# A change to a kernel

A Trainium2 kernel in raw Bass. Each change is traced through the code before it is run; then its result is given, and at the end why.

## The inputs

From the reference program:

~~~python
kernel_name = 'mk_gnn_resnorm_d4_gnn_r16_52c12a'
~~~

The reference program's inputs, by name, type and shape:

~~~text
x: float32 [6250, 32]
src: int32 [200000]
dst: int32 [200000]
edge_attr_16: float32 [200000, 16]
edge_attr_2: float32 [200000, 2]
edge_attr_32: float32 [200000, 32]
L0_gnn_eps: float32 [1]
L1_gnn_beta: float32 [1]
L2_gnn_weight: float32 [25, 32, 32]
L2_gnn_root_weight: float32 [32, 32]
L2_gnn_bias: float32 [32]
L3_gnn_edge_W: float32 [5, 16, 8]
L3_gnn_edge_b: float32 [5, 8]
L3_gnn_pre_W: float32 [5, 4, 24, 8]
L3_gnn_pre_b: float32 [5, 4, 8]
L3_gnn_post_W: float32 [5, 4, 32, 8]
L3_gnn_post_b: float32 [5, 4, 8]
L3_gnn_lin_W: float32 [5, 32, 32]
L3_gnn_lin_b: float32 [5, 32]
~~~

## The kernel

This version passes the check below. Parts that the changes do not touch are left out, as marked.

~~~python
from contextlib import ExitStack
import concourse.bass as bass
from concourse import mybir
F32 = mybir.dt.float32
I32 = mybir.dt.int32
BF16 = mybir.dt.bfloat16
F16 = mybir.dt.float16
F32R = mybir.dt.float32r
ALU = mybir.AluOpType
ACT = mybir.ActivationFunctionType
AXX = mybir.AxisListType.X
NN = 6250
NC = 49
NP = 128 * NC
E = 200000
J = 1568
NE = 128 * J
C = 56
NCH = J // C
H = 14
NG = J // H
GR = 7
NGR = NC // GR
PH = 13
GROUPS = ((0, 13), (13, 12), (25, 12), (37, 12))
PG = len(GROUPS)
KP = 24
# ... lines 28 to 35 stand in the diff
KP0 = 22
# ... lines 37 to 50 stand in the diff
R2 = 8
TURN0 = 2
TURN_T = (8, 20)
TURN_S = (26, 38)
KW = 7 * 32
def turn(k, n):
    return k - 2 if k >= 3 else max(b for b in range(n) if b % 3 == k) - n + 1
class Chain:
    def __init__(self, sem):
        self.sem, self.n = sem, 0
    def up(self, instruction):
        self.n += 1
        return self.n
class Named:
    def __init__(self, make, tag, names, ended=()):
        self.sems, self.base = {}, {}
        free = list(ended)
        for n in names.split():
            self.sems[n], self.base[n] = free.pop(0) if free else (make(f"{tag}_{n}"), 0)
    def __getitem__(self, name):
        return self.sems[name]
    def at(self, name, value):
        return self.sems[name], self.base[name] + value
    def over(self, **ended):
        return [(self.sems[n], self.base[n] + v) for n, v in ended.items()]
def program(nc, x, src, dst, ea16, ea2, ea32, eps, beta, w2, root2, bias2,
            eW, eb, pW, pb, poW, pob, lW, lb, out):
    ctx = ExitStack()
    with ctx:
        ctx.enter_context(nc.allow_non_contiguous_dma(reason="small weights, flags and index rows"))
        def sem(name):
            return ctx.enter_context(nc.semaphore(name))
        def dram(name, shape, dt=F32):
            return nc.dram_tensor(name, shape, dt, kind="Internal").ap()
        def sb(st, name, shape, dt=F32):
            return st.enter_context(nc.sbuf_tensor(name, shape, dt))
        U = {"src": dram("U_src", [NE, 1], I32), "dst": dram("U_dst", [NE, 1], I32),
             "a2": dram("U_a2", [NE, 2]), "a16": dram("U_a16", [NE, 16]), "a32": dram("U_a32", [NE, 32])}
        R = dram("R", [NE, 52])
        KT = dram("KT", [NG, 128, H], BF16)
        KG = dram("KG", [J, 128], F16)
        AT = dram("AT", [16 * J, 128])
        T0 = dram("T0", [NP, 32])
        T1 = dram("T1", [NP, 33])
        NH = dram("NH", [NP, 32])
        Y = dram("Y", [NP, 25 * 32])
        TQ = dram("TQ", [NP, 32])
        S0 = dram("S0", [NE + NP, 32])
        W0 = dram("W0", [NE + 16, 32])
        W1 = dram("W1", [NE + 16, 34])
        W3 = dram("W3", [NE + 16, 64])
        ps = [ctx.enter_context(nc.psum_tensor(f"ps{i}", [128, 512], F32)) for i in range(4)]
        psv = ctx.enter_context(nc.psum_tensor("psv", [128, 2048], F32))
        ps += [psv[:, 512 * i:512 * i + 512] for i in range(4)]
        ident = sb(ctx, "ident", [128, 128])
        slt = sb(ctx, "slt", [128, 128])
        iot = sb(ctx, "iot", [128, 128], BF16)
        ioti = sb(ctx, "ioti", [128, 128], I32)
        iotp = sb(ctx, "iotp", [128, 1])
        iotpi = sb(ctx, "iotpi", [128, 1], I32)
        nodei = sb(ctx, "nodei", [128, NC], I32)
        nodef = sb(ctx, "nodef", [128, NC])
        RX = sb(ctx, "RX", [128, NC, 32])
        zer = RX[:, 0:32, :].rearrange("p a b -> p (a b)")
        padi = sb(ctx, "padi", [64, 11], I32)
        X = sb(ctx, "X", [128, NC, 32])
        cnt = sb(ctx, "cnt", [128, NC])
        first = sb(ctx, "first", [128, NC])
        lastq = sb(ctx, "lastq", [128, NC], I32)
        startq = sb(ctx, "startq", [128, NC], I32)
        srcs = sb(ctx, "srcs", [128, J], I32)
        m01 = sb(ctx, "m01", [128, J])
        mneg = sb(ctx, "mneg", [128, J])
        pe = sb(ctx, "pe", [128, 4])
        feq = sb(ctx, "feq", [128, 1], I32)
        k0i = sb(ctx, "k0i", [128, 1], I32)
        cs = sb(ctx, "cnts", [128, NC])
        contT = sb(ctx, "contT", [64, 128])
        wT = sb(ctx, "wT", [64, 128])
        bcol = sb(ctx, "bcol", [128, 2])
# ... lines 131 to 345 left out
        z3 = Named(sem, "l3", "g0 g1 g2 e ob oh red ne add scan lay o0 o1 kb0 kb1 tq out qn parts pk mm eev mr z zt zts "
                              "nmm masks xc xt xts pq",
                   z1.over(g0=16 * (C - KP) * 14, g1=16 * (C - KP) * 14, starts=16 * NC, root=2, tab=2, hat=1,
                           tabd=16, hatd=16, sl=16 * NCH, lays=NCH, fm=NCH, filled=NCH, score=2 * NCH, ev=NCH, em=NCH,
                           av=NCH, spread=NCH, prod=NCH, scan=2 * NCH, lay=3 * NCH, o0=16 * 14, o1=16 * 14, lastT=2,
                           fa=1, fea=1, fb=1, feb=1, carry=2, carryT=2, kb0=8 * NB1 * NCH, kb1=8 * NB1 * NCH, ob=PG * NB1 * NCH,
                           oh=PG * NB1 * NCH, ne=2 * NCH, pk=KP * NCH, red=RED0 + KP * NCH, parts=1))
# ... lines 353 to 980 left out
        def layer0_s(e):
            def widen(m, g):
                if m == NB0 * NCH:
                    return
                e.wait_ge(z0["ob"], PG * m + g + 1)
                if g == 0 and m >= 2:
                    e.wait_ge(z0["pk"], SB0 * (m - 1))
                e.copy(OH0[m % 2][:, g, :], OB0[g % 2]).then_inc(z0["oh"], 1)
# ... lines 989 to 1003 left out
            for g in range(PG):
                widen(0, g)
            for c in range(NCH):
                widen(NB0 * c + 1, 0)
                if c:
                    relu(c - 1)
                for g in range(1, PG):
                    widen(NB0 * c + 1, g)
# ... lines 1012 to 1014 left out
                for g in range(PG):
                    widen(NB0 * c + 2, g)
# ... lines 1017 to 1020 left out
        def layer0_v(e, vc):
# ... lines 1022 to 1075 left out
            for c in range(NCH):
                for k in range(KP0):
                    take(c, k)
                    one_hots(NB0 * c + k // SB0 + 1, SPREAD0[k % SB0])
# ... lines 1080 to 1137 left out
        def layer1_sp(e):
            def keys(m):
                if m >= NB1 * NCH:
                    return
                j = C * (m // NB1) + C - KP + SB1 * (m % NB1)
# ... lines 1143 to 1164 left out
            for c in range(NCH):
                keys(NB1 * c + 2)
                if c:
                    store(c - 1)
                keys(NB1 * c + 3)
                if c + 1 < NCH:
                    start_load(c + 1)
                keys(NB1 * c + 4)
# ... lines 1173 to 1178 left out
        def layer1_t(e):
            def pick(i, r):
                if r % KPH == 0:
                    e.wait_ge(z1["ne"], i * 4 + r // KPH + 1)
                if r % SB1 == 0:
                    e.wait_ge(z1["oh"], i * 2 * NB1 * PG + PG * (r // SB1 + 1))
# ... lines 1185 to 1212 left out
        def products2_t(e, g):
            xt = XT2[g % 2]
            e.wait_ge(z1["sq"], NGR + g + 1)
            if g:
                e.wait_ge(*z2.at("xts", 2 * g))
            for c in range(GR):
                x_ = e.transpose(ps[c // 4][0:32, 128 * (c % 4):128 * (c % 4) + 128], X[:, GR * g + c, :], ident[:, :])
                if c in (3, GR - 1):
                    x_.then_inc(z2["xt"], 1)
            for c in range(GR):
                if c in (0, 4):
                    e.wait_ge(*z2.at("xts", 2 * g + 1 + c // 4))
                for h in range(2):
                    n = 2 * (GR * g + c) + h
                    if n >= 4:
                        e.wait_ge(*z2.at("evs", n - 3))
                    e.matmul(ps[2 + n % 4][:, 0:400], xt[:, 128 * c:128 * c + 128],
                             w2s[:, :, :].rearrange("i k o -> i (k o)")[:, 400 * h:400 * h + 400],
                             start=True, stop=True).then_inc(z2["mm"], 1)
            if g:
                e.wait_ge(*z2.at("rx", g))
            for c in range(GR):
                x_ = e.matmul(ps[6][:, 32 * c:32 * c + 32], xt[:, 128 * c:128 * c + 128], rt[:, :], start=True, stop=True)
            x_.then_inc(z2["rmm"], 1)
        def products2_s(e, g):
            for h in range(2):
                w = (4, 3)[h]
                e.wait_ge(*z2.at("xt", 2 * g + h + 1))
                if g >= 2 and h == 0:
                    e.wait_ge(*z2.at("rmm", g - 1))
                e.copy(XT2[g % 2][:, 512 * h:512 * h + 128 * w], ps[h][0:32, 0:128 * w]).then_inc(z2["xts"], 1)
            for c in range(GR):
                q = GR * g + c
                for h in range(2):
                    n = 2 * q + h
                    e.wait_ge(*z2.at("mm", n + 1))
                    if q >= 4 and h == 0:
                        e.wait_ge(*z2.at(f"y{q % 4}", 16 * (q // 4)))
                    e.copy(Yb[q % 4][:, 400 * h:400 * h + 400], ps[2 + n % 4][:, 0:400]).then_inc(z2["evs"], 1)
        def root2_v(e, g):
            c0 = GR * g
            e.wait_ge(*z2.at("rmm", g + 1))
            e.tensor_tensor(RX[:, c0:c0 + GR, :], ps[6][:, 0:32 * GR].rearrange("p (a b) -> p a b", b=32),
                            bb[:, None, :].to_broadcast([128, GR, 32]), ALU.add).then_inc(z2["rx"], 1)
        def layer1_s(e):
            def widen(m, g):
                if m == NB1 * NCH:
                    return
                e.wait_ge(z1["ob"], PG * m + g + 1)
                if g == 0 and m >= 2:
                    e.wait_ge(z1["pk"], SB1 * (m - 1))
                e.copy(OH1[m % 2][:, g, :], OB1[g % 2]).then_inc(z1["oh"], 1)
            def exps(c):
                s = c % 2
                e.wait_ge(z1["score"], 2 * c + 1)
                e.activation(V1[:, 32, 1:C + 1], ev[:, :], ACT.Exp).then_inc(z1["ev"], 1)
                e.wait_ge(z1["score"], 2 * c + 2)
                e.activation(av[:, 0, :], av[:, 0, :], ACT.Exp).then_inc(z1["em"], 1)
                if c >= 2:
                    e.wait_ge(z1[f"o{s}"], 16 * (c // 2))
                e.copy(O1[s][:, :, 33], M1[:, 1 + c * C:1 + c * C + C]).then_inc(z1["lay"], 1)
            def spread(c):
                e.wait_ge(z1["av"], c + 1)
                e.copy(MA[:, :, 1:C + 1], av[:, 1, None, :].to_broadcast([128, 33, C])).then_inc(z1["spread"], 1)
            def lay(c):
                for f0, f1 in ((0, 17), (17, 33)):
                    e.wait_ge(z1["scan"], 2 * c + (2 if f0 else 1))
                    e.copy(O1[c % 2][:, :, f0:f1], OF1[:, f0:f1, 1:C + 1].rearrange("p f j -> p j f")).then_inc(z1["lay"], 1)
            e.wait_ge(z1["root"], 1)
            e.activation(st[:, 0, :], st[:, 0, :], ACT.Sqrt).then_inc(z1["root"], 1)
            weights3_s(e)
            for g in range(PG):
                widen(0, g)
            for c in range(NCH):
                widen(NB1 * c + 1, 0)
                widen(NB1 * c + 1, 1)
                if c:
                    exps(c - 1)
                widen(NB1 * c + 1, 2)
                if c:
# ... lines 1293 to 1303 stand in the diff
                e.copy(MF[:, :, 1:C + 1], m01[:, None, c * C:c * C + C].to_broadcast([128, 32, C])).then_inc(z1["fm"], 1)
                for g in range(PG):
                    widen(NB1 * c + 3, g)
            exps(NCH - 1)
            spread(NCH - 1)
            lay(NCH - 1)
            e.wait_ge(z1["fa"], 1)
            e.activation(fe[:, 0, :], fe[:, 0, :], ACT.Exp).then_inc(z1["fea"], 1)
            e.wait_ge(z1["fb"], 1)
            e.activation(fe[:, 5, :], fe[:, 5, :], ACT.Exp).then_inc(z1["feb"], 1)
            e.wait_ge(z1["ma"], 1)
            e.activation(fs[:, 2:4], fs[:, 2:4], ACT.Exp).then_inc(z1["mea"], 1)
            for g in range(NGR):
                layernorm_s(e, GR * g, GR * g + GR, NGR + g)
                if g:
                    products2_s(e, g - 1)
            products2_s(e, NGR - 1)
        def layer1_v(e, vc):
            flat1 = psv[:, 0:33 * (C + 1)]
            MFf, MAf, OFf = (t_[:, :, :].rearrange("p f j -> p (f j)") for t_ in (MF, MA, OF1))
            def one_hots(m, groups):
                if m == NB1 * NCH or not groups:
                    return
                if groups[0] == 0:
                    e.wait_ge(z1[f"kb{m % 2}"], 16 * (m // 2 + 1))
                for g in groups:
                    if PG * m + g >= 2:
                        e.wait_ge(z1["oh"], PG * m + g - 1)
                    e.tensor_scalar(OB1[g % 2], KB1[m % 2][:, :], ramp[:, g:g + 1], None, ALU.is_equal).then_inc(z1["ob"], 1)
            def others(c, half):
                j0 = c * C + C - KP + KPH * half
                if c:
                    e.wait_ge(z1["pk"], KP * (c - 1) + KPH * (half + 1))
                e.tensor_tensor(OT1[:, KPH * half:KPH * (half + 1), :], hpb[:, j0:j0 + KPH, None].to_broadcast([128, KPH, PH]),
                                iot[:, None, 0:PH].to_broadcast([128, KPH, PH]), ALU.not_equal).then_inc(z1["ne"], 1)
            def take(c, k):
                if k == 0 and c >= 2:
                    e.wait_ge(z1["prod"], c - 1)
                e.wait_ge(z1["pk"], KP * c + k + 1)
                e.tensor_reduce(G1[c % 2][:, C - KP + k, 0:33],
                                ps[k % 3][:, 0:F1 * PH].rearrange("p (h f) -> p f h", f=F1)[:, 0:33, :],
                                AXX, ALU.max).then_inc(z1["red"], 1)
            def fill(c):
                e.wait_ge(z1["lays"], c + 1)
                if c:
                    e.wait_ge(z1["scan"], 2 * c)
                    vc.up(e.tensor_copy(V1[:, :, 0], OF1[:, :, C]).then_inc(vec, 1))
                    e.wait_ge(vec, vc.n)
                    b_ = vc.up(e.tensor_copy(V1[:, 0:32, 0], K1[:, :]).then_inc(vec, 1))
                else:
                    vc.up(e.memset(MF[:, :, 0], 0.0).then_inc(vec, 1))
                    vc.up(e.memset(V1[:, :, 0], 0.0).then_inc(vec, 1))
                    e.wait_ge(z1["k0"], 16)
                    b_ = vc.up(e.tensor_copy(V1[:, 0:32, 1], K0[:, :]).then_inc(vec, 1))
                e.wait_ge(vec, b_)
                e.wait_ge(z1["fm"], c + 1)
                e.tensor_tensor_scan(flat1[:, 0:32 * (C + 1)], MFf, flat1[:, 0:32 * (C + 1)], 0.0,
                                     ALU.mult, ALU.add).then_inc(z1["filled"], 1)
                e.wait_ge(z1["filled"], c + 1)
                b_ = vc.up(e.tensor_copy(K1[:, :], V1[:, 0:32, C]).then_inc(vec, 1))
                e.wait_ge(vec, b_)
                if c:
                    b_ = vc.up(e.tensor_copy(V1[:, 0:32, 0], OF1[:, 0:32, C]).then_inc(vec, 1))
                    e.wait_ge(vec, b_)
                else:
                    b_ = vc.up(e.memset(V1[:, 0:32, 0], 0.0).then_inc(vec, 1))
                    e.wait_ge(vec, b_)
            def chunk(c):
                s, j0 = c % 2, c * C
                sums = V1[:, 0:32, 1:C + 1].rearrange("p f j -> p j f")
                e.wait_ge(z1["red"], RED0 + KP * (c + 1))
                e.wait_ge(z1[f"g{s}"], 16 * (C - KP) * (c // 2 + 1))
                if c:
                    e.wait_ge(z1["lay"], 3 * c)
                a = vc.up(e.tensor_tensor(P1, G1[s][:, :, 0:32], sums, ALU.mult).then_inc(vec, 1))
                yield
                e.wait_ge(vec, a)
                a = vc.up(e.tensor_reduce(ev[:, :], P1, AXX, ALU.add).then_inc(vec, 1))
                yield
                e.wait_ge(vec, a)
# ... lines 1384 to 1444 left out
            for c in range(NCH):
                steps = chunk(c - 1) if c else iter(())
                for k in range(KP):
                    take(c, k)
                    one_hots(NB1 * c + k // SB1 + 1, SPREAD1[k % SB1])
# ... lines 1450 to 1815 left out
        def layer3_t(e):
# ... lines 1817 to 1882 left out
            for l in range(5):
# ... lines 1884 to 1886 left out
                with nc.Fori(l * NCH, (l + 1) * NCH, engines=[e.engine], hint_back_edge=True,
                             head_slot={e.engine: 0}) as i:
                    for k in range(KP):
                        pick(i, k)
                        if k in MIX:
                            mix(l, i, MIX.index(k))
# ... lines 1893 to 1978 left out
        def layer3_v(e, vc):
# ... lines 1980 to 2100 left out
            for l in range(5):
                for c in range(NCH):
                    i = l * NCH + c
                    for k in range(KP):
                        r = KP * i + k
                        take(r)
                        one_hots(r // SB + 1, SPREAD[k % SB])
# ... lines 2108 to 2250 left out
~~~

## The check

Each version is built for the chip and then run in the instruction-level simulator with its race detector on. The run must end, and the outputs must be finite and agree with the reference within bounds. A version can fail by a data race, a semaphore race, a deadlock, NaN or inf, wrong values, a read of memory that it has not written, or a refusal by the build. The simulator fills memory that was never written with NaN and refuses most reads of bytes that still belong to an earlier tile.

## Change 1, to the kernel above

~~~diff
--- before.py
+++ after.py
@@ -28,8 +28,8 @@
 KPH = KP // 2
 SB = 12
 NB3 = KP // SB
-SPREAD = ((), (), (0,), (), (1,), (), (2,), (), (3,), (), (), ())
-MIX = (16, 18, 20, 22)
+SPREAD = ((0,), (), (1,), (), (2,), (), (3,), (), (), (), (), ())
+MIX = (14, 17, 20, 23)
 ALL3 = 5 * NCH
 BIG = 3.0e38
 FAR = 2.0 ** 100
@@ -37,14 +37,14 @@
 SB0 = 11
 NB0 = KP0 // SB0
 HIST = NG // NCH
-SPREAD0 = ((), (), (0,), (), (1,), (), (2,), (), (3,), (), ())
+SPREAD0 = ((0,), (), (1,), (), (2,), (), (3,), (), (), (), ())
 COUNT_V = (0, 6, 12, 17)
 COUNT_T = (2, 8, 14, 19)
 RED0 = 4
 F1 = 34
 SB1 = 8
 NB1 = KP // SB1
-SPREAD1 = ((), (0,), (), (1,), (), (2,), (), (3,))
+SPREAD1 = ((0,), (1,), (2,), (3,), (), (), (), ())
 CQ = 7
 C2 = 14
 N2 = J // C2
@@ -1293,11 +1293,12 @@
                     spread(c - 1)
                 widen(NB1 * c + 1, 3)
                 widen(NB1 * c + 2, 0)
+                widen(NB1 * c + 2, 1)
                 if c:
                     lay(c - 1)
                 e.wait_ge(z1["sl"], 16 * (c + 1))
                 e.copy(V1[:, 0:32, 1:C + 1].rearrange("p f j -> p j f"), S1[:, :, :]).then_inc(z1["lays"], 1)
-                for g in (1, 2, 3):
+                for g in (2, 3):
                     widen(NB1 * c + 2, g)
                 if c:
                     e.wait_ge(z1["filled"], c)
~~~

### Trace

1. Hunks in diff order.
 - `SPREAD` (layer 3, `SB = 12`): groups 0..3 move from k%12 = 2,4,6,8 to 0,2,4,6. `MIX` moves from 16,18,20,22 to 14,17,20,23.
 - `SPREAD0` (`SB0 = 11`): the same groups move from 2,4,6,8 to 0,2,4,6. It touches OB0, `ob`, `oh`.
 - `SPREAD1` (`SB1 = 8`): groups move from 1,3,5,7 to 0,1,2,3. It touches OB1, KB1, `ob`, `oh`, `kb`.
 - `layer1_s`: `widen(3c+2, 1)` moves ahead of `lay(c-1)` and the `lays` copy. It touches OH1, OB1, `ob`, `oh`.

2. Are counts and shapes kept? Each tuple keeps its length (12, 11, 8), holds every group once and stays ascending, so `ob` still rises as PG*m+g+1. `MIX` keeps four distinct entries below 24, so `MIX.index(k)` gives 0..3. `widen` order stays 0,1,2,3 and the `oh` numbering is unchanged. No operand or size changes.

3. Can an earlier `one_hots` overwrite OB1 before it is widened? Writing (m,g) waits for `oh >= PG*m+g-1`, which is the widening of global index PG*m+g-2, the previous user of the same parity. For (3c+1,0) that is 12c+3, the increment of `widen(3c,2)`. The wait travels with the call. KB1 is guarded by `kb >= 16*(m//2+1)` at group 0, also unmoved. No race arises there.

4. Can the moved `widen(3c+2,1)` race on OH1? For m >= 2 the reuse wait `pk >= SB1*(m-1)` sits at g == 0, just before it on the same queue, and sequencing holds it there. It reads OB1[1] after `ob >= 12c+10`. OH1 and OB1 are separate from the OF1, O1, V1 and S1 used by the calls it now passes.

5. Does layer 1 form a cycle? With middle c, Vector order is take k, then one-hots.
 - k=2, (3c+1,2) needs `oh` 12c+5, `widen(3c+1,0)`: its `pk >= 24c` is met. k=3 needs `widen(3c+1,1)`, printed before `exps`.
 - k=8, (3c+2,0) needs 12c+7, `widen(3c+1,2)`, after `exps(c-1)`. k=9 needs `widen(3c+1,3)`, after `spread(c-1)`, hence `av >= c`. Is av too late now? `pick` at r=8 already waits for `oh` = 12c+8, so take(c,8), which precedes both, depended on this all along. Those demands are no stronger than the old one.
 - k=10 needs `widen(3c+2,0)`, with `pk >= 24c+8` met by take 8.
 - k=11 needs 12c+10, `widen(3c+2,1)`. Behind `lay(c-1)` this would have demanded `scan` 2c by k=11; the moved line removes that.
 - k=16: pick 16 needs `oh` 12c+12, so `lay` and `lays` already come before take 16. (3c+3,0) needs 12c+11, covered. Its key row follows `store(c-1)`, which presumably waits for that same lay.
 - k=18 needs `widen(3c+3,0)`, behind `filled >= c`. Chunk c-1 multiplies by the filled sums, and its scan came before take 16, so fill(c-1) is past.

6. Ends of layer 1. At c=0 the scalar queue skips exps, spread and lay; (1,0) waits for `oh` 3, supplied by the initial `widen(0,g)`. At the last c, m = 3*NCH returns in both `one_hots` and `widen`, so totals agree with `ob=PG*NB1*NCH` and `oh=PG*NB1*NCH`.

7. Could the scalar queue now block before `lay` on `ob` 12c+10? Vector issues that at k=9, needing only `widen(3c+1,3)`, already demanded by take 8. Closed.

8. Layer 0. (2c+1,3) at k=6 needs `oh` 8c+6, `widen(2c+1,1)`, issued after `relu(c-1)`. Formerly this bound sat at k=8, so relu's input must be issued two slots sooner. (2c+2,2) at k=15 needs `widen(2c+2,0)`, past left-out lines, formerly at k=17; its `pk` threshold 22c+11 is met. The chunk steps and the relu wait are left out, so this is a real but unproved deadlock risk.

9. Layer 3. The one-hots move two slots earlier. Mix 0 runs after pick 14, leaving Vector able to reach take 14. A mix input made at slots 15 or 16 would hang, but mix bodies and waits are left out. Its semaphores count calls, whose number and order stay the same.

10. Weighing: every printed wait holds. The riskiest access is the OH1 write by the moved `widen(3c+2,1)`, closed by the g == 0 `pk` wait and by `ob >= PG*m+g+1`. The remaining risk is a deadlock in unseen layer 0 or layer 3 steps; no printed line establishes one. A pass is forecast.

Verdict before the run: it passes the check (chance of passing: 72 in 100).

### Result

The version passed the check. It also gave the right result on a Trainium2 chip.

## Why change 1 passed

A near version deadlocked:

~~~text
DeadlockException: Deadlock detected!
simulate(): machine quiescent with 36 timeline(s) still parked — deadlock:
  core 0 I-1034: parked on SemWait { wait: SyncWait { sync_type: semaphore, id: 218, ant_name: Some("l1_lay"), wait_mode: sem_ge_imm, wait_value: Some(3), wait_reg: None }, receive_overhead_ns: 0 }
  core 0 I-23935: parked on SemWait { wait: SyncWait { sync_type: semaphore, id: 235, ant_name: Some("l1_oh"), wait_mode: sem_ge_imm, wait_value: Some(22), wait_reg: None }, receive_overhead_ns: 7 }
[cut]
~~~

From that version to this one:

~~~diff
--- before.py
+++ after.py
@@ -1294,9 +1294,10 @@
                 widen(NB1 * c + 1, 3)
                 widen(NB1 * c + 2, 0)
+                widen(NB1 * c + 2, 1)
                 if c:
                     lay(c - 1)
                 e.wait_ge(z1["sl"], 16 * (c + 1))
                 e.copy(V1[:, 0:32, 1:C + 1].rearrange("p f j -> p j f"), S1[:, :, :]).then_inc(z1["lays"], 1)
-                for g in (1, 2, 3):
+                for g in (2, 3):
                     widen(NB1 * c + 2, g)
                 if c:
~~~

The rule comes from the code. `one_hots` makes Vector wait for `oh >= PG*m+g-1`, so Vector cannot pass a slot until Scalar has finished the widening two groups back. With `SPREAD1 = ((0,), (1,), (2,), (3,), ...)`, group 3 of m = 3c+2 falls at k = 11 and needs `oh` 12c+10, the increment of `widen(3c+2,1)`.

For c = 1 that is 22, the value in the near version's message on `l1_oh`. There `widen(3c+2,1)` stood behind `lay(c-1)`, whose waits on `scan` reach 2c. Those scans are in left-out lines, evidently of `chunk(c-1)`, whose steps Vector takes up in the same k loop; the cut message does not show the wait on `scan`. Vector stopped at k = 11 before finishing them, so Scalar stayed in `lay(0)` and the two closed a cycle. The parked `l1_lay` wait for 3 fits: `exps(0)` and `lay(0)` together supply three increments. Its waiter is likely the left-out `store(0)`.

The added `widen(NB1 * c + 2, 1)` before `lay(c-1)` supplies the 22. Its own needs are met: `ob` 12c+10 comes at k = 9, and the `pk` wait at g == 0 precedes it on Scalar. In the original kernel the group-3 wait came only at k = 15, which left Vector four more slots to finish the scans.

The trace in hindsight. The forecast was right. Step 5 decided it: "k=11 needs 12c+10, `widen(3c+2,1)`", and behind `lay(c-1)` this would have demanded `scan` 2c. At c = 1 the count is 22, as in the message. Step 7 closed the return path through `ob`. Step 5 guessed at the left-out `store(c-1)`; that the scans of chunk c-1 come before take 16 it derived from the `oh` wait of pick 16. Steps 8 and 9 left doubts over left-out layer 0 and layer 3 lines. The pass shows that neither hangs, and the chip run also gave the right result.

To carry over. When one-hot work on one engine moves to earlier slots, compute for each slot the widening it waits for. Then check that this widening does not stand on the other engine's queue behind a wait for work the first engine issues only later.
